# A change to a kernel

A Trainium2 kernel in raw Bass. Each change is traced through the code before it is run; then its result is given, and at the end why.

## The inputs

From the reference program:

~~~python
kernel_name = 'mk_seq_preln_d1_jaxref_r8_30298d'
_drawn_inputs = setup_inputs
def setup_inputs(seed: int=0):
    np.random.seed(seed)
    _w = jnp.asarray
    def _L0_attn_setup():
        import jax, jax.numpy as jnp
        import numpy as np
        D_MODEL = 128
        N_HEADS = 16
        D_HEAD = D_MODEL // N_HEADS
        B, L = (2, 256)
        key = jax.random.key(seed)
        ks = jax.random.split(key, 9)
        s = 1.0 / np.sqrt(D_MODEL)
        inp = {'x': jax.random.normal(ks[0], (B, L, D_MODEL), dtype=jnp.float32)}
        for i, name in enumerate(['wq', 'wk', 'wv', 'wo']):
            inp[name + '_w'] = jax.random.normal(ks[1 + 2 * i], (D_MODEL, D_MODEL), dtype=jnp.float32) * s
            inp[name + '_b'] = jax.random.normal(ks[2 + 2 * i], (D_MODEL,), dtype=jnp.float32) * 0.01
        return inp
    _L0_attn_in = _L0_attn_setup()
    def _L0_ffn_setup():
        import jax, jax.numpy as jnp
        import numpy as np
        NUM_EXPERTS = 8
        TOP_K = 2
        key = jax.random.key(seed)
        ks = jax.random.split(key, 6)
        B, S, D, H, E = (4, 128, 128, 256, NUM_EXPERTS)
        x = jax.random.normal(ks[0], (B, S, D), dtype=jnp.float32)
        Wg = jax.random.normal(ks[1], (D, E), dtype=jnp.float32) * 0.02
        W1 = jax.random.normal(ks[2], (E, D, H), dtype=jnp.float32) * 0.02
        b1 = jax.random.normal(ks[3], (E, H), dtype=jnp.float32) * 0.02
        W2 = jax.random.normal(ks[4], (E, H, D), dtype=jnp.float32) * 0.02
        b2 = jax.random.normal(ks[5], (E, D), dtype=jnp.float32) * 0.02
        return {'x': x, 'Wg': Wg, 'W1': W1, 'b1': b1, 'W2': W2, 'b2': b2}
    _L0_ffn_in = _L0_ffn_setup()
    _d = {'L0_attn_x': _L0_attn_in['x'], 'L0_attn_wq_w': _L0_attn_in['wq_w'], 'L0_attn_wq_b': _L0_attn_in['wq_b'], 'L0_attn_wk_w': _L0_attn_in['wk_w'], 'L0_attn_wk_b': _L0_attn_in['wk_b'], 'L0_attn_wv_w': _L0_attn_in['wv_w'], 'L0_attn_wv_b': _L0_attn_in['wv_b'], 'L0_attn_wo_w': _L0_attn_in['wo_w'], 'L0_attn_wo_b': _L0_attn_in['wo_b'], 'L0_ffn_Wg': _L0_ffn_in['Wg'], 'L0_ffn_W1': _L0_ffn_in['W1'], 'L0_ffn_b1': _L0_ffn_in['b1'], 'L0_ffn_W2': _L0_ffn_in['W2'], 'L0_ffn_b2': _L0_ffn_in['b2']}
    _x0 = _d['L0_attn_x']
    _d['L0_attn_x'] = jax.random.normal(jax.random.fold_in(jax.random.key(seed), 1), (8, 512, 128), dtype=_x0.dtype)
    del _x0
    return _d
def setup_inputs(seed=0):
    import zlib
    import numpy as np
    out = dict(_drawn_inputs(seed))
    spreads = {}
    factors = {'L0_attn_wq_b': 5.877,
     'L0_attn_wk_b': 8.0,
     'L0_attn_wv_b': 8.0,
     'L0_attn_wo_b': 200.0,
     'L0_ffn_Wg': 21.42,
     'L0_ffn_W1': 24.238,
     'L0_ffn_b1': 178.831,
     'L0_ffn_W2': 8.0,
     'L0_ffn_b2': 200.0}
    for name, (base, spread) in spreads.items():
        noise = np.random.default_rng([zlib.crc32(name.encode()), seed]).standard_normal(out[name].shape)
        drawn = base * np.exp(spread * noise) if base else spread * noise
        out[name] = jnp.asarray(drawn.astype(out[name].dtype))
    for name, factor in factors.items():
        out[name] = (out[name] * factor).astype(out[name].dtype)
    return out
~~~

## The kernel

This version passes the check below. Parts that the changes do not touch are left out, as marked.

~~~python
from contextlib import ExitStack
import concourse.bass as bass
from concourse import mybir
ALU = mybir.AluOpType
ACT = mybir.ActivationFunctionType
AX_X = mybir.AxisListType.X
F32 = mybir.dt.float32
BF16 = mybir.dt.bfloat16
I32 = mybir.dt.int32
U32 = mybir.dt.uint32
P = 128
HEADS = 16
DH = P // HEADS
EPS = 1e-5
def wait(eng, sem, value, most=None):
    if isinstance(value, int):
        value = value if most is None else min(value, most)
        if value <= 0:
            return
    eng.wait_ge(sem, value)
# ... lines 21 to 26 left out
def preln_linear_attention_moe(nc, x, w_qkv, b_qkvo, w_o, w_gate, w1, b1, w2, b2, out):
    B, L, D = x.shape
    E, _, H = w1.shape
    T = L // P
    N = B * T
    TOKENS = N * P
    HC = H // P
    OUTER = D * DH
    K = 2
    ROW = D + 2
    REGION = TOKENS + P
    PAD_BLOCK = E * REGION
    NOWHERE = K * TOKENS
    G = 16
    W = 4
    READ = 8
    STATE_AFTER = 7
    BLOCKS = (K * TOKENS + E * (P - 1)) // P
    EARLY = 5
    FIRST = (K * EARLY * L - E * (P - 1)) // P
    FIRST -= FIRST % READ
    REST = BLOCKS - FIRST
    GROUPS = (B - 2, B - 1, B)
    QE = len(GROUPS) * E
    CLOSING = [(b * T, T) for b in range(B - 1)] + [((B - 1) * T + u, T // 2) for u in range(0, T, T // 2)]
# ... lines 52 to 58 stand in the diff
            return ctx.enter_context(nc.sbuf_tensor(name, shape, dt))
        def sem(name):
            return ctx.enter_context(nc.semaphore(name))
        dispatched = nc.dram_tensor("dispatched", [PAD_BLOCK + P, ROW], F32, kind="Internal").ap()
        returned = nc.dram_tensor("returned", [K * TOKENS, D], F32, kind="Internal").ap()
        ident = sb("ident", [P, P])
        causal = sb("causal", [P, P])
        earlier = sb("earlier", [P, P], BF16)
        ones = sb("ones", [P, P], BF16)
        headmask = sb("headmask", [P, P])
        expert_no = sb("expert_no", [P, E])
        region_of = sb("region_of", [1, QE])
        region_h = sb("region_h", [P, E], BF16)
        block_no = sb("block_no", [1, BLOCKS])
        block_row = sb("block_row", [1, BLOCKS])
# ... lines 74 to 84 left out
        w2_sb = sb("w2_sb", [P, HC, E * D])
# ... lines 86 to 88 left out
        b2_parts = sb("b2_parts", [P, E * D], BF16)
# ... lines 90 to 121 left out
        picked = sb("picked", [P, B + 1, T + 1, E], BF16)
        place_of = sb("place_of", [P, T, K, E])
        slot = sb("slot", [P, N * K], I32)
        cnt_i = sb("cnt_i", [1, QE], I32)
        expert_step = sb("expert_step", [1, QE])
        end_row = sb("end_row", [1, E], I32)
        one_row = sb("one_row", [1, QE])
# ... lines 129 to 131 left out
        taken = sb("taken", [1, QE + E])
        n_rest = sb("n_rest", [1, QE])
        end_rest = sb("end_rest", [1, QE])
        start_row = sb("start_row", [1, QE + 1])
        jump = [sb(f"jump{i}", [1, m]) for i, m in enumerate((E, QE))]
        past = [sb("past0", [1, FIRST, E])[:, :, :], bias_bc[0:1, 0:REST * QE // 2].bitcast(BF16).rearrange("p (m e) -> p m e", m=REST)]
        skipped = [sb("skipped0", [1, FIRST, E])[:, :, :], sb("skipped1", [1, REST, QE])[:, :, :]]
        row_f = [sb(f"row_f{i}", [1, m]) for i, m in enumerate((FIRST, REST))]
        expert_f = [sb(f"expert_f{i}", [1, m]) for i, m in enumerate((FIRST, REST))]
        row_at = [sb(f"row_at{i}", [1, m], I32) for i, m in enumerate((FIRST, REST))]
        w1_at = [sb(f"w1_at{i}", [1, m], I32) for i, m in enumerate((FIRST, REST))]
        b1_at = [sb(f"b1_at{i}", [1, m], I32) for i, m in enumerate((FIRST, REST))]
        w2_at = [sb(f"w2_at{i}", [1, m], I32) for i, m in enumerate((FIRST, REST))]
        xt = sb("xt", [P, G, ROW])
        xT = sb("xT", [P, W, P])
        w1_of = sb("w1_of", [P, W, H])
        hT = sb("hT", [P, W, HC, P])
        y_sb = sb("y_sb", [P, G, D])
        ps = ctx.enter_context(nc.psum_tensor("ps", [P, 8, 512], F32))
        ps_run = [ps[:, 2:4, :], ps[:, 4:6, :]]
        ps_qkv = ps[:, 0, 0:3 * D]
        ps_lg = ps[:, 0, 3 * D:3 * D + T * E].rearrange("p (t e) -> p t e", t=T)
        ps_state = ps[:, 1, 0:D]
        ps_expert = ps[:, 1, D:D + E]
        ps_T1 = ps[:, 6, 0:P]
        ps_qT = ps[:, 6, P:2 * P]
        ps_oT = ps[:, 6, 2 * P:3 * P]
        ps_T2 = ps[:, 6, 3 * P:4 * P]
        ps_att = ps[:, 7, 0:P]
        ps_place = ps[:, 7, P:P + T * E].rearrange("p (t e) -> p t e", t=T)
        ps_cnt = ps[0:1, 1, D + E:D + 2 * E]
        ps_cnts = ps[0:1, 1, D + E:D + E + QE]
        ps_qT_last = [ps[:, 0, 0:P], ps[:, 0, P:2 * P]]
# ... lines 165 to 173 stand in the diff
        w_qkv_in, w_o_in, w_g_in, w_ffn = sem("w_qkv_in"), sem("w_o_in"), sem("w_g_in"), sem("w_ffn")
        bias_in, bias_step, bias_done = sem("bias_in"), sem("bias_step"), sem("bias_done")
        eps_done, first_done = sem("eps_done"), sem("first_done")
        stats_raw, stats_done, log1_done, rstd_done, norm_done = sem("stats_raw"), sem("stats_done"), sem("log1_done"), sem("rstd_done"), sem("norm_done")
        xn_done, T1_done, xnT_done = sem("xn_done"), sem("T1_done"), sem("xnT_done")
        qkv_mm, qkv_done, qT_mm, qT_done = sem("qkv_mm"), sem("qkv_done"), sem("qT_mm"), sem("qT_done")
        outer_pool, outer_dve, run_done, kv_done, state_done = sem("outer_pool"), sem("outer_dve"), sem("run_done"), sem("kv_done"), sem("state_done")
# ... lines 181 to 193 left out
        table_done = [sem("first_table_done"), sem("rest_table_done")]
        b2_in, b2_step, b2_done = sem("b2_in"), sem("b2_step"), sem("b2_done")
        xt_in = [sem(f"xt_in{t}") for t in range(G)]
        TX_done, xT_done, w1_done, h_mm, hT_done, y_mm, y_done = (
            sem("TX_done"), sem("xT_done"), sem("w1_done"), sem("h_mm"), sem("hT_done"), sem("y_mm"), sem("y_done"))
        return_done = [sem(f"return_done{t}") for t in range(G)]
# ... lines 200 to 206 left out
        def returns(t, n):
            return (n - t - 1) // G + 1 if n > t else 0
# ... lines 209 to 218 left out
        back_t = returned.rearrange("(b t p k) d -> b p t (k d)", b=B, t=T, k=K)
# ... lines 220 to 232 left out
        def numbers(table, n):
            part, at = (0, n) if n < FIRST else (1, n - FIRST)
            last = min(at + READ, (FIRST, REST)[part])
            return part, table[part][0:1, at:last]
        @block.sync
        def _(sp):
# ... lines 239 to 244 left out
            for b in range(2, B):
# ... lines 246 to 249 left out
            for c in range(HC):
                sp.dma_start(w2_sb[:, c, :].rearrange("p (e d) -> p e d", e=E),
# ... lines 252 to 255 left out
            sp.dma_start(dispatched[PAD_BLOCK:PAD_BLOCK + P, :], padding[:, :]).then_inc(pads_done, 16)
            row_of = {}
            def load_block(n):
                if n == FIRST:
                    sp.wait_ge(end_row_done, 1)
                    for row in read(mybir.EngineType.SP, end_row[0:1, 0:E], PAD_BLOCK):
                        sp.dma_start(dispatched[bass.ds(row, P), :], padding[:, :]).then_inc(pads_done, 16)
                if n % READ == 0:
                    part, at = numbers(row_at, n)
                    sp.wait_ge(table_done[part], 4)
                    row_of.update(enumerate(read(mybir.EngineType.SP, at, PAD_BLOCK), n))
                if n == 0:
                    sp.wait_ge(dispatch_first, 16 * K * T * EARLY)
                if n == FIRST:
                    sp.wait_ge(pads_done, 16 * (E + 1))
                    sp.wait_ge(dispatch_rest, 16 * K * (N - T * EARLY))
                wait(sp, return_done[n % G], 16 * (n // G))
                sp.dma_start(xt[:, n % G, :], dispatched[bass.ds(row_of[n], P), :]).then_inc(xt_in[n % G], 16)
            for n in range(BLOCKS):
                load_block(n)
            for u, (g, tiles) in enumerate(CLOSING):
                b = g // T
                if b + 1 in GROUPS or b == 0:
                    if g % T == 0:
                        for t in range(G):
# ... lines 281 to 285 left out
        def _(pool):
            pool.wait_ge(fills, 1)
            pool.affine_select(out=ident[:, :], in_=ident[:, :], compare_op=ALU.not_equal, fill=1.0,
                               base=0, pattern=[[-1, P]], channel_multiplier=1).then_inc(ident_done, 1)
            pool.wait_ge(fills, N_FILLS)
            pool.affine_select(out=causal[:, :], in_=causal[:, :], compare_op=ALU.is_ge, fill=0.0,
                               base=0, pattern=[[1, P]], channel_multiplier=-1).then_inc(masks_done, 1)
            hm = heads(headmask[:, :])
            pool.affine_select(out=hm, in_=hm, compare_op=ALU.is_ge, fill=0.0,
                               base=0, pattern=[[-DH, HEADS], [0, DH]], channel_multiplier=1).then_inc(masks_done, 1)
            pool.affine_select(out=earlier[:, :], in_=earlier[:, :], compare_op=ALU.is_ge, fill=0.0,
                               base=-1, pattern=[[1, P]], channel_multiplier=-1).then_inc(consts, 1)
            pool.wait_ge(masks_done, 2)
            pool.affine_select(out=hm, in_=hm, compare_op=ALU.is_ge, fill=0.0,
# ... lines 300 to 302 left out
            pool.iota(region_of[:, :], pattern=[[0, len(GROUPS)], [REGION, E]], base=0, channel_multiplier=0,
# ... lines 304 to 308 left out
            def outer_product(g):
# ... lines 310 to 313 left out
                k = heads(qkv[:, g % QKV_RING, D:2 * D]).unsqueeze(2).to_broadcast([P, HEADS, DH, DH])
                v = heads(qkv[:, g % QKV_RING, 2 * D:3 * D]).unsqueeze(3).to_broadcast([P, HEADS, DH, DH])
                pool.tensor_tensor(outer[:, g % OUTER_RING, :].rearrange("p (h b a) -> p h b a", h=HEADS, b=DH), k, v,
                                   ALU.mult).then_inc(outer_pool, 1)
                if g == 0:
                    pool.iota(padding[:, D:ROW].bitcast(I32), pattern=[[0, ROW - D]], base=NOWHERE, channel_multiplier=0).then_inc(consts, 1)
                    pool.iota(block_no[:, :], pattern=[[1, BLOCKS]], base=0, channel_multiplier=0,
                              allow_small_or_imprecise_dtypes=True).then_inc(consts, 1)
                    pool.iota(block_row[:, :], pattern=[[P, BLOCKS]], base=0, channel_multiplier=0,
                              allow_small_or_imprecise_dtypes=True).then_inc(consts, 1)
                    pool.memset(one_row[:, :], 1.0).then_inc(consts, 1)
            def dispatch(g):
# ... lines 326 to 329 left out
                for k in range(K):
                    pool.indirect_dma_start(
                        out=dispatched[:, :], out_offset=bass.IndirectOffsetOnAxis(ap=slot[:, g * K + k:g * K + k + 1], axis=0),
                        in_=rows[:, g, k, :], in_offset=None).then_inc(dispatch_first if g < T * EARLY else dispatch_rest, 16)
            def b2_split(g):
                if g == 3:
                    pool.wait_ge(b2_in, 16)
                    pool.memset(b2_parts[:, :], 0.0).then_inc(b2_step, 1)
                    pool.tensor_copy(b2_high[:, :], b2_bc[:, :]).then_inc(b2_step, 1)
                elif g == 5:
                    pool.wait_ge(b2_step, 2)
                    pool.tensor_tensor(b2_bc[:, :], b2_bc[:, :], b2_high[:, :], ALU.subtract).then_inc(b2_step, 1)
                elif g == 7:
                    pool.wait_ge(b2_step, 3)
                    pool.tensor_copy(b2_middle[:, :], b2_bc[:, :]).then_inc(b2_step, 1)
                elif g == 9:
                    pool.wait_ge(b2_step, 4)
                    pool.wait_ge(outer_pool, 5)
                    pool.tensor_copy(b2_parts[0:1, :], b2_high[0:1, :]).then_inc(b2_done, 1)
                    pool.wait_ge(b2_done, 1)
                    pool.tensor_copy(b2_parts[32:33, :], b2_middle[32:33, :]).then_inc(b2_done, 1)
                    pool.wait_ge(b2_done, 2)
                    pool.tensor_tensor(b2_parts[64:65, :], b2_bc[64:65, :], b2_middle[64:65, :], ALU.subtract).then_inc(b2_done, 1)
                    pool.wait_ge(b2_done, 3)
            def send_back(n):
                wait(pool, y_done, n + 1)
                apart(pool)
                pool.indirect_dma_start(
                    out=returned[:, :], out_offset=bass.IndirectOffsetOnAxis(ap=xt[:, n % G, D:D + 1].bitcast(I32), axis=0),
                    in_=y_sb[:, n % G, :], in_offset=None,
                    bounds_check=K * TOKENS - 1, oob_is_err=False).then_inc(return_done[n % G], 16)
            for s in range(N + 16):
                if s >= 16:
                    dispatch(s - 16)
                if s < N:
                    outer_product(s)
# ... lines 366 to 369 left out
        def _(act):
            act.wait_ge(bias_step, 1)
            for part in range(3):
                act.dma_start(bias_bc[32 * part:32 * part + 1, :], b_qkvo.rearrange("(one n) -> one n", one=1)).then_inc(bias_in, 16)
            act.wait_ge(eps_done, 1)
            act.preload_act_table_set("natural_log_exp_and_others")
            act.activation(first_log[:, :], eps[:, :], ACT.Ln).then_inc(first_done, 1)
            def deviation1(n):
                own = AHEAD[n]
                act.wait_ge(stats_done, own.stop)
                act.activation(log1[:, own.start:own.stop], mv[:, own.start:own.stop, 1], ACT.Ln, bias=eps[:, 0:1]).then_inc(log1_done, 1)
# ... lines 381 to 388 stand in the diff
                               accum_out=mean2[:, g:g + 1]).then_inc(mean2_done, 1)
            def spread2_out(g):
                wait(act, mean2_done, g + 1)
                act.activation(unread[:, 1, :], tile(g), ACT.Square, bias=mean2[:, g:g + 1],
                               accum_out=spread2[:, g:g + 1]).then_inc(spread2_done, 1)
            def variance_log2(g):
# ... lines 395 to 399 left out
            def shift2_out(g):
                wait(act, rstd2_done, g + 1)
                act.activation(norm2[:, g, 1:2], mean2[:, g:g + 1], ACT.Identity, scale=norm2[:, g, 0:1]).then_inc(norm2_done, 1)
            def chosen(g):
# ... lines 404 to 408 left out
                for u in range(T):
                    act.activation(rows[:, g + 1 - T + u, :, D + 1], top[:, u, 0:K], ACT.Identity,
                                   scale=grec[:, u:u + 1]).then_inc(chosen_done, 1)
            def normalize(g):
                wait(act, norm_done, 1 + (g >= AHEAD[1].start) + (g >= AHEAD[2].start))
                wait(act, T1_done, g + 1 - RING)
                act.activation(xn[:, g % RING, :], tile(g), ACT.Identity, bias=norm[:, g, 1:2],
                               scale=norm[:, g, 0:1]).then_inc(xn_done, 1)
            def xnT_out(g):
                wait(act, T1_done, g + 1)
                wait(act, qkv_mm, g + 1 - RING)
                act.activation(xnT[:, g % RING, :], ps_T1, ACT.Identity).then_inc(xnT_done, 1)
            def qkv_out(g):
# ... lines 422 to 427 left out
                act.activation(qkv[:, g % QKV_RING, :], ps_qkv, ACT.Identity).then_inc(qkv_done, 1)
# ... lines 429 to 440 left out
            def rows_out(g):
# ... lines 442 to 446 left out
                act.activation(rows[:, g, :, 0:D], tile(g).unsqueeze(1).to_broadcast([P, K, D]), ACT.Identity,
                               bias=norm2[:, g, 1:2], scale=norm2[:, g, 0:1]).then_inc(rows_done, 1)
            def qT_out(g):
# ... lines 450 to 453 left out
                act.activation(qT[:, g % T, :], ps_qT if g < N - 2 else ps_qT_last[g + 2 - N], ACT.Identity).then_inc(qT_done, 1)
            def oT_out(g):
                wait(act, oT_mm, g + 1)
                wait(act, att_mm, g + 1 - RING)
                act.activation(oT[:, g % RING, :], ps_oT, ACT.Identity).then_inc(oT_done, 1)
            def xn2T_out(g):
                wait(act, T2_done, g + 1)
                wait(act, lg_mm, g + 1 - RING)
                act.activation(xn2T[:, g % RING, :], ps_T2 if g < N - 7 else ps_T2_last[g % 2], ACT.Identity).then_inc(xn2T_done, 1)
            bias_at = {}
            def bias_registers(n):
                if n % READ == 0:
                    part, at = numbers(b1_at, n)
                    act.wait_ge(table_done[part], 3)
                    bias_at.update(enumerate(read(mybir.EngineType.Activation, at, (E - 1) * HC), n))
# ... lines 469 to 475 stand in the diff
                if n == 0:
                    act.wait_ge(w_ffn, (2 + HC) * 16)
                for c in range(HC):
                    act.activation(hT[:, n % W, c, :], ps_h[n % 2][:, c * P:(c + 1) * P], ACT.Relu,
                                   bias=b1_col[:, bass.ds(bias_at[n] + c, 1)]).then_inc(hT_done, 1)
            block_stages = [(1, xT_out), (3, hT_out), (-3, bias_registers)]
# ... lines 482 to 484 left out
            deviation1(0)
# ... lines 486 to 532 left out
        def _(dve):
            dve.memset(bias_bc[:, :], 0.0).then_inc(bias_step, 1)
            dve.memset(eps[:, :], EPS).then_inc(eps_done, 1)
            dve.memset(ident[:, :], 0.0).then_inc(fills, 1)
# ... lines 537 to 541 left out
            dve.memset(ones[:, :], 1.0).then_inc(bias_done, 1)
            dve.memset(bias_parts[:, :], 0.0).then_inc(bias_step, 1)
            dve.memset(picked[:, 0, T, :], 0.0).then_inc(before_done, 1)
            def mean1_out(b):
                own = range(b * T, (b + 1) * T)
                dve.wait_ge(x_in[b], 16)
                for g in own:
                    dve.bn_stats(stats[:, g, :], tile(g)).then_inc(stats_raw, 1)
                for g in own:
                    dve.wait_ge(stats_raw, g + 1)
                    dve.bn_aggr(mv[:, g, :], stats[:, g, :]).then_inc(stats_done, 1)
            def scale1_out(n):
                own = AHEAD[n]
# ... lines 555 to 562 stand in the diff
                dve.tensor_tensor(tile(g), ps_att if g < N - T else ps_att_last[g + T - N], tile(g), ALU.add).then_inc(x2_done, 1)
            def outer_product(g):
                if g % 2 == 0:
                    return
                wait(dve, qkv_done, g + 1)
                wait(dve, run_done, g + 1 - OUTER_RING)
                k = heads(qkv[:, g % QKV_RING, D:2 * D]).unsqueeze(2).to_broadcast([P, HEADS, DH, DH])
                v = heads(qkv[:, g % QKV_RING, 2 * D:3 * D]).unsqueeze(3).to_broadcast([P, HEADS, DH, DH])
                dve.tensor_tensor(outer[:, g % OUTER_RING, :].rearrange("p (h b a) -> p h b a", h=HEADS, b=DH), k, v,
                                  ALU.mult).then_inc(outer_dve, 1)
            def attend(g):
# ... lines 574 to 576 left out
                q = heads(qkv[:, g % QKV_RING, 0:D]).unsqueeze(2).to_broadcast([P, HEADS, DH, DH])
                run = ps_run[g % 2].rearrange("p u f -> p (u f)").rearrange("p (h b a) -> p h b a", h=HEADS, b=DH)
                dve.tensor_tensor(prod[:, g % 2, :].rearrange("p (h b a) -> p h b a", h=HEADS, b=DH), run, q,
                                  ALU.mult).then_inc(prod_done, 1)
            def state_out(g):
# ... lines 582 to 585 left out
                dve.tensor_tensor(state[:, g % T, :], ps_state, headmask[:, :], ALU.mult).then_inc(state_done, 1)
            def attend_sum(g):
                wait(dve, prod_done, g + 1)
                wait(dve, oT_mm, g + 1 - RING)
                dve.tensor_reduce(o_sb[:, g % RING, :], prod[:, g % 2, :].rearrange("p (f a) -> p f a", a=DH),
                                  AX_X, ALU.add).then_inc(o_done, 1)
            def over_e(ap):
                return ap[:, :].unsqueeze(2).to_broadcast([P, T, E])
# ... lines 594 to 598 left out
            def last_shift():
                dve.wait_ge(last_rstd, 1)
                dve.scalar_tensor_tensor(out=norm2[:, N - T:N, 1], in0=mv[:, N - T:N, 0], scalar=-1.0, in1=norm2[:, N - T:N, 0],
                                         op0=ALU.mult, op1=ALU.mult).then_inc(last_norm, 1)
            def softmax_start(g):
# ... lines 604 to 607 left out
                dve.tensor_reduce(gmax[:, :], logits, AX_X, ALU.max).then_inc(gmax_done, 1)
                wait(dve, gmax_done, batches(g))
                dve.tensor_tensor(shifted[:, :, :], logits, over_e(gmax), ALU.subtract).then_inc(shift_done, 1)
            def softmax_end(g):
                if g % T < T - 1:
                    return
                b = g // T
                wait(dve, exp_done, b + 1)
                wait(dve, chosen_done, T * b)
                for u in range(T):
                    dve.max(top[:, u, :], expd[:, u, :]).then_inc(top_done, 1)
                dve.tensor_reduce(gsum[:, :], expd[:, :, :], AX_X, ALU.add).then_inc(gsum_done, 1)
                for u in range(T):
                    wait(dve, top_done, T * b + u + 1)
                    apart(dve)
                    dve.max_index(top_i[:, u, :], top[:, u, :], expd[:, u, :]).then_inc(topi_done, 1)
                wait(dve, topi_done, g + 1)
                wait(dve, expert_done, 1)
                if g + STATE_AFTER < N - 2:
                    wait(dve, kv_done, states(g + STATE_AFTER))
                numbers_e = ps_expert if g + STATE_AFTER < N - 2 else expert_no[:, :]
                dve.tensor_tensor(pick[:, :, :, :], top_i[:, :, 0:K].unsqueeze(3).to_broadcast([P, T, K, E]),
                                  numbers_e.unsqueeze(1).unsqueeze(1).to_broadcast([P, T, K, E]),
                                  ALU.is_equal).then_inc(pick_done, 1)
                wait(dve, gsum_done, b + 1)
                dve.reciprocal(grec[:, :], gsum[:, :]).then_inc(grec_done, 1)
                wait(dve, pick_done, b + 1)
                with nc.allow_low_precision("zero or one is exact in bfloat16"):
                    dve.tensor_reduce(picked[:, b, 0:T, :], pick[:, :, :, :].rearrange("p t k e -> p t e k"),
                                      AX_X, ALU.add).then_inc(picked_done, 1)
                wait(dve, picked_done, b + 1)
                wait(dve, before_done, b + 1)
                with nc.allow_low_precision("whole numbers up to 64 are exact in bfloat16"):
                    dve.tensor_reduce(picked[:, b + 1, T, :], picked[:, b, :, :].rearrange("p t e -> p e t"),
                                      AX_X, ALU.add).then_inc(before_done, 1)
            def places(g):
# ... lines 644 to 647 left out
                dve.tensor_tensor(place_of[:, :, :, :], pick[:, :, :, :], ps_place.unsqueeze(2).to_broadcast([P, T, K, E]),
                                  ALU.mult).then_inc(placeof_done, 1)
                wait(dve, placeof_done, b + 1)
                with nc.allow_low_precision("a single term of each sum is not zero"):
                    dve.tensor_reduce(slot[:, b * T * K:(b + 1) * T * K].rearrange("p (t k) -> p t k", t=T), place_of[:, :, :, :],
                                      AX_X, ALU.add).then_inc(slot_done, 1)
            mean1_out(0)
            scale1_out(0)
            dve.wait_ge(bias_in, 3 * 16)
            dve.tensor_copy(bias_high[:, :], bias_bc[:, :]).then_inc(bias_step, 1)
            dve.wait_ge(bias_step, 3)
            dve.tensor_tensor(bias_rest[:, :], bias_bc[:, :], bias_high[:, :], ALU.subtract).then_inc(bias_step, 1)
            dve.tensor_copy(bias_parts[0:1, :], bias_high[0:1, :]).then_inc(bias_done, 1)
            dve.wait_ge(bias_step, 4)
            dve.tensor_copy(bias_middle[:, :], bias_rest[:, :]).then_inc(bias_step, 1)
            dve.wait_ge(bias_step, 5)
# ... lines 664 to 672 stand in the diff
            steps = 0
            def step(ins):
                nonlocal steps
                steps += 1
                ins.then_inc(table_step, 1)
                dve.wait_ge(table_step, steps)
            def experts_of(i):
# ... lines 680 to 688 stand in the diff
            def first_table():
                dve.wait_ge(consts, N_CONSTS)
                dve.wait_ge(cnt_read, 1)
                step(dve.tensor_scalar(cnt_i[:, 0:E], cnt_i[:, 0:E], P.bit_length() - 1, None, ALU.arith_shift_right))
                step(dve.tensor_copy(n_full[:, :], cnt_i[:, 0:E]))
                step(dve.tensor_tensor_scan(end_full[:, :], one_row[:, 0:E], n_full[:, :], 0.0, ALU.mult, ALU.add))
                step(dve.tensor_scalar(jump[0][:, :], n_full[:, :], -float(P), float(REGION), ALU.mult, ALU.add))
                step(dve.tensor_tensor(past[0], block_no[:, 0:FIRST].unsqueeze(2).to_broadcast([1, FIRST, E]),
# ... lines 697 to 703 stand in the diff
                step(dve.memset(end_first[:, 0:1], 0.0))
                step(dve.tensor_scalar(end_first[:, 1:E + 1], end_full[:, :], float(FIRST), None, ALU.min))
                step(dve.tensor_tensor(taken[:, 0:E], end_first[:, 1:E + 1], end_first[:, 0:E], ALU.subtract))
                step(dve.memset(expert_step[:, :], 1.0))
                for q in range(1, len(GROUPS)):
                    step(dve.memset(expert_step[:, q * E - 1:q * E], float(1 - E)))
                step(dve.memset(start_row[:, QE:QE + 1], float(PAD_BLOCK)))
            def rest_ends():
                dve.wait_ge(cnt_mm, 2)
                dve.tensor_tensor(end_row[:, :], ps_cnts[:, QE - E:QE], region_of[0:1, 0:E], ALU.add).then_inc(end_row_done, 1)
                step(dve.tensor_scalar(cnt_i[:, :], ps_cnts, float(P - 1), None, ALU.add))
                step(dve.tensor_scalar(cnt_i[:, :], cnt_i[:, :], P.bit_length() - 1, None, ALU.arith_shift_right))
# ... lines 716 to 738 stand in the diff
                    part, at = numbers(w1_at, n)
                    dve.wait_ge(table_done[part], 3)
                    w1_from.update(enumerate(read(mybir.EngineType.DVE, at, (E - 1) * H), n))
            def w1_out(n):
                if n == 0:
                    dve.wait_ge(w_ffn, (2 + HC) * 16)
                wait(dve, h_mm, n + 1 - W)
                dve.tensor_copy(w1_of[:, n % W, :], w1_sb[:, bass.ds(w1_from[n], H)]).then_inc(w1_done, 1)
# ... lines 747 to 764 stand in the diff
            for g in range(N - T, N):
                add_residual(g)
                last_statistics(g)
            last_shift()
            softmax_start(N - T - 1)
            softmax_end(N - T - 1)
            places(N - T - 1)
            first_table()
            left_by_first()
            softmax_start(N - 1)
            softmax_end(N - 1)
# ... lines 776 to 787 stand in the diff
                dve.wait_ge(back_in[u], 16)
                dve.tensor_tensor(x2_u, x2_u, y_u[:, :, 0, :], ALU.add).then_inc(first_added, 1)
                dve.wait_ge(first_added, u + 1)
                dve.tensor_tensor(x2_u, x2_u, y_u[:, :, 1, :], ALU.add).then_inc(both_added, 1)
        @block.tensor
        def _(pe):
            def transpose1(g):
# ... lines 795 to 797 left out
                pe.transpose(ps_T1, xn[:, g % RING, :], ident[:, :]).then_inc(T1_done, 1)
                if g == 0:
                    unread(2)
            def project(g):
# ... lines 802 to 810 left out
                pe.matmul(ps_qkv, ones[:, :], bias_parts[:, 0:3 * D], start=False, stop=True).then_inc(qkv_mm, 1)
            def q_transposed(g):
# ... lines 813 to 818 left out
                pe.transpose(ps_qT, qkv[:, g % QKV_RING, 0:D], ident[:, :]).then_inc(qT_mm, 1)
# ... lines 820 to 838 left out
            def o_transposed(g):
# ... lines 840 to 843 left out
                mm = pe.matmul(ps_oT, o_sb[:, g % RING, :], ident[:, :], start=True, stop=(g % T == 0))
# ... lines 845 to 848 left out
            def project_out(g):
# ... lines 850 to 854 left out
                pe.matmul(ps_att, ones[:, :], bias_parts[:, 3 * D:4 * D], start=False, stop=True).then_inc(att_mm, 1)
            def transpose2(g):
# ... lines 857 to 859 left out
                pe.transpose(ps_T2, rows[:, g, 0, 0:D], ident[:, :]).then_inc(T2_done, 1)
# ... lines 861 to 867 left out
            def rank(g):
                if g % T < T - 1:
                    return
                b = g // T
                if b == 0:
                    pe.wait_ge(consts, 4)
                wait(pe, picked_done, b + 1)
                wait(pe, before_done, b + 1)
                wait(pe, x2_done, g + 5, N - T + 1)
                wait(pe, placeof_done, b)
                pe.matmul(ps_place, earlier[:, :], picked[:, b, 0:T, :], start=True, stop=False, skip_group_check=True)
                for u in range(T - 1):
                    pe.matmul(ps_place[:, u + 1:T, :], ones[:, :],
                              picked[:, b, u, :].unsqueeze(1).to_broadcast([P, T - 1 - u, E]),
                              start=False, stop=False, skip_group_check=True)
                pe.matmul(ps_place, ones[:, :], picked[:, b, T, :].unsqueeze(1).to_broadcast([P, T, E]),
                          start=False, stop=False, skip_group_check=True)
                pe.matmul(ps_place, ones[:, :], region_h[:, :].unsqueeze(1).to_broadcast([P, T, E]),
                          start=False, stop=True, skip_group_check=True).then_inc(place_mm, 1)
            def unread(n):
                for _ in range(n):
                    pe.matmul(ps[:, 2, 0:P], ident[:, :], ident[:, :], start=True, stop=True)
            pe.wait_ge(ident_done, 1)
            unread(9)
            def count_first():
                pe.wait_ge(before_done, EARLY + 1)
                pe.wait_ge(state_done, states(N - 3) - 1)
                pe.matmul(ps_cnt, ones[:, 0:1], picked[:, EARLY, T, :], start=True, stop=True).then_inc(cnt_mm, 1)
            def count_groups():
                pe.wait_ge(before_done, B + 1)
                pe.matmul(ps_cnts, ones[:, 0:1], picked[:, GROUPS[0]:B + 1, T, :], start=True, stop=True).then_inc(cnt_mm, 1)
            w2_from = {}
            def registers(n):
                if n % READ == 0:
                    part, at = numbers(w2_at, n)
                    pe.wait_ge(table_done[part], 3)
                    w2_from.update(enumerate(read(mybir.EngineType.PE, at, (E - 1) * D), n))
            def transpose_x(n):
# ... lines 906 to 913 stand in the diff
                wait(pe, hT_done, HC * (n - 1))
                for c in range(HC):
                    mm = pe.matmul(ps_h[n % 2][:, c * P:(c + 1) * P], w1_of[:, n % W, c * P:(c + 1) * P], xT[:, n % W, :],
                                   start=True, stop=True)
                mm.then_inc(h_mm, 1)
            def output(n):
                if n == 0:
# ... lines 921 to 930 stand in the diff
            for s in range(-2, N + 3):
                for lag, stage in tile_stages:
                    if s == N + 2 and stage is sum_state:
                        count_first()
                    if 0 <= s - lag < N:
                        stage(s - lag)
            def last_q_transposed(g):
                wait(pe, qkv_done, N)
                wait(pe, shift_done, batches(N - 2 * T - 1))
                pe.transpose(ps_qT_last[g + 2 - N], qkv[:, g % QKV_RING, 0:D], ident[:, :]).then_inc(qT_mm, 1)
# ... lines 941 to 943 left out
            def last_o_transposed(g):
# ... lines 945 to 948 left out
                mm = pe.matmul(ps_oT, o_sb[:, g % RING, :], ident[:, :], start=True, stop=(g % T == 0))
# ... lines 950 to 954 left out
            def last_project_out(g):
# ... lines 956 to 964 left out
                pe.matmul(att, ones[:, :], bias_parts[:, 3 * D:4 * D], start=False, stop=True).then_inc(att_mm, 1)
            def last_transpose2(g):
# ... lines 967 to 970 left out
                pe.transpose(ps_T2_last[g % 2], rows[:, g, 0, 0:D], ident[:, :]).then_inc(T2_done, 1)
# ... lines 972 to 977 left out
                    wait(pe, state_done, states(N - 1))
                logits = ps_lg if g < N - T else ps_lg_last
                pe.matmul(logits[:, g % T, :], xn2T[:, g % RING, :], wg_sb[:, :], start=True, stop=True).then_inc(lg_mm, 1)
            last_q_transposed(N - 2)
            last_q_transposed(N - 1)
            last_o_transposed(N - 4)
# ... lines 984 to 995 stand in the diff
            last_project_out(N - 1)
            last_transpose2(N - 5)
            last_gate(N - 7)
            last_gate(N - 6)
            last_gate(N - 5)
            last_transpose2(N - 4)
# ... lines 1002 to 1005 left out
            rank(N - T - 1)
# ... lines 1007 to 1009 left out
            rank(N - 1)
# ... lines 1011 to 1038 left out
~~~

## The check

Each version is built for the chip and then run in the instruction-level simulator with its race detector on. The run must end, and the outputs must be finite and agree with the reference within bounds. A version can fail by a data race, a semaphore race, a deadlock, NaN or inf, wrong values, a read of memory that it has not written, or a refusal by the build. The simulator fills memory that was never written with NaN and refuses most reads of bytes that still belong to an earlier tile.

## Change 1, to the kernel above

~~~diff
--- before.py
+++ after.py
@@ -52,7 +52,7 @@
     RING = 4
     OUTER_RING = 4
     QKV_RING = 3 * T
-    AHEAD = [range(0, T), range(T, 2 * T), range(2 * T, N)]
+    AHEAD = [range(0, T), range(T, 3 * T), range(3 * T, N)]
     assert D == P and T == 4 and H == HC * P
     with ExitStack() as ctx:
         def sb(name, shape, dt=F32):
@@ -165,9 +165,9 @@
         ps_att_last = [ps[:, 7, 0:P], ps[:, 5, 0:P], ps[:, 4, 0:P], ps[:, 5, 0:P]]
         ps_T2_last = [ps[:, 2, 0:P], ps[:, 3, 0:P]]
         ps_lg_last = ps[:, 1, 2 * D:2 * D + T * E].rearrange("p (t e) -> p t e", t=T)
-        ps_x = ps[:, 2, 0:P]
+        ps_x = [ps[:, 2, 0:P], ps[:, 0, 0:P]]
         ps_h = [ps[:, 3 + u, 0:H] for u in range(2)]
-        ps_y = ps[:, 5, 0:D]
+        ps_y = [ps[:, 5 + u, 0:D] for u in range(2)]
         passed, fills, ident_done, masks_done, ids_done, consts = (
             sem("passed"), sem("fills"), sem("ident_done"), sem("masks_done"), sem("ids_done"), sem("consts"))
         x_in = [sem(f"x_in{b}") for b in range(B)]
@@ -381,8 +381,8 @@
                 act.wait_ge(log1_done, n + 1)
                 act.activation(norm[:, own.start:own.stop, 0], log1[:, own.start:own.stop], ACT.Exp, scale=-0.5).then_inc(rstd_done, 1)
             def deviations_ahead(g):
-                if g == 1 or g == 4:
-                    deviation1(1 if g == 1 else 2)
+                if g == 2 or g == 9:
+                    deviation1(1 if g == 2 else 2)
             def mean2_out(g):
                 wait(act, x2_done, g + 1)
                 act.activation(unread[:, 0, :], tile(g), ACT.Identity, scale=-1.0 / D,
@@ -469,7 +469,7 @@
             def xT_out(n):
                 wait(act, TX_done, n + 1)
                 wait(act, h_mm, n + 1 - W)
-                act.activation(xT[:, n % W, :], ps_x, ACT.Identity).then_inc(xT_done, 1)
+                act.activation(xT[:, n % W, :], ps_x[n % 2], ACT.Identity).then_inc(xT_done, 1)
             def hT_out(n):
                 wait(act, h_mm, n + 1)
                 wait(act, y_mm, n + 1 - W)
@@ -555,8 +555,11 @@
                 dve.wait_ge(rstd_done, n + 1)
                 dve.scalar_tensor_tensor(out=norm[:, own.start:own.stop, 1], in0=mv[:, own.start:own.stop, 0], scalar=-1.0,
                                          in1=norm[:, own.start:own.stop, 0], op0=ALU.mult, op1=ALU.mult).then_inc(norm_done, 1)
+            def statistics_ahead(g):
+                if 1 <= g <= 4:
+                    mean1_out(g + 3)
             def scales_ahead(g):
-                if g == 0:
+                if g == 5:
                     scale1_out(2)
             def add_residual(g):
                 wait(dve, att_mm, g + 1)
@@ -664,9 +667,9 @@
             dve.tensor_copy(bias_parts[32:33, :], bias_middle[32:33, :]).then_inc(bias_done, 1)
             dve.tensor_tensor(bias_parts[64:65, :], bias_rest[64:65, :], bias_middle[64:65, :], ALU.subtract).then_inc(bias_done, 1)
             mean1_out(1)
+            mean1_out(2)
             scale1_out(1)
-            for b in range(2, B):
-                mean1_out(b)
+            mean1_out(3)
             dve.wait_ge(masks_done, 3)
             dve.wait_ge(consts, 4)
             dve.tensor_copy(ps_expert, expert_no[:, :]).then_inc(expert_done, 1)
@@ -680,9 +683,6 @@
                 dve.tensor_scalar(w1_at[i][:, :], expert_f[i][:, :], float(E - 1), float(H), ALU.min, ALU.mult).then_inc(table_done[i], 1)
                 dve.tensor_scalar(b1_at[i][:, :], expert_f[i][:, :], float(E - 1), float(HC), ALU.min, ALU.mult).then_inc(table_done[i], 1)
                 dve.tensor_scalar(w2_at[i][:, :], expert_f[i][:, :], float(E - 1), float(D), ALU.min, ALU.mult).then_inc(table_done[i], 1)
-            def rows_from(i, m, e):
-                step(dve.tensor_tensor(skipped[i], past[i], jump[i][:, :].unsqueeze(1).to_broadcast([1, m, e]), ALU.mult))
-                step(dve.tensor_reduce(row_f[i][:, :], skipped[i], AX_X, ALU.add))
             def count_first():
                 dve.wait_ge(cnt_mm, 1)
                 dve.tensor_copy(cnt_i[:, 0:E], ps_cnt).then_inc(cnt_read, 1)
@@ -697,7 +697,8 @@
                                        end_full[:, :].unsqueeze(1).to_broadcast([1, FIRST, E]), ALU.is_ge))
                 step(dve.tensor_reduce(expert_f[0][:, :], past[0], AX_X, ALU.add))
                 experts_of(0)
-                rows_from(0, FIRST, E)
+                step(dve.tensor_tensor(skipped[0], past[0], jump[0][:, :].unsqueeze(1).to_broadcast([1, FIRST, E]), ALU.mult))
+                step(dve.tensor_reduce(row_f[0][:, :], skipped[0], AX_X, ALU.add))
                 step(dve.tensor_tensor(row_f[0][:, :], row_f[0][:, :], block_row[:, 0:FIRST], ALU.add))
                 dve.tensor_scalar(row_at[0][:, :], row_f[0][:, :], float(PAD_BLOCK), None, ALU.min).then_inc(table_done[0], 1)
             def left_by_first():
@@ -716,23 +717,33 @@
                 step(dve.tensor_copy(taken[:, E:QE + E], cnt_i[:, :]))
                 step(dve.tensor_tensor(n_rest[:, :], taken[:, E:QE + E], taken[:, 0:QE], ALU.subtract))
                 step(dve.tensor_tensor_scan(end_rest[:, :], one_row[:, :], n_rest[:, :], 0.0, ALU.mult, ALU.add))
-            def rest_experts():
-                with nc.allow_low_precision("zero or one is exact in bfloat16"):
-                    step(dve.tensor_tensor(past[1], block_no[:, 0:REST].unsqueeze(2).to_broadcast([1, REST, QE]),
-                                           end_rest[:, :].unsqueeze(1).to_broadcast([1, REST, QE]), ALU.is_ge))
-                step(dve.tensor_tensor(skipped[1], past[1], expert_step[:, :].unsqueeze(1).to_broadcast([1, REST, QE]), ALU.mult))
-                step(dve.tensor_reduce(expert_f[1][:, :], skipped[1], AX_X, ALU.add))
-                experts_of(1)
-            def rest_rows():
-                step(dve.scalar_tensor_tensor(out=start_row[:, 0:QE], in0=taken[:, 0:QE], scalar=float(P), in1=region_of[:, :],
-                                              op0=ALU.mult, op1=ALU.add))
-                step(dve.tensor_tensor(jump[1][:, :], start_row[:, 1:QE + 1], start_row[:, 0:QE], ALU.subtract))
-                step(dve.scalar_tensor_tensor(out=jump[1][:, :], in0=n_rest[:, :], scalar=-float(P), in1=jump[1][:, :],
-                                              op0=ALU.mult, op1=ALU.add))
-                rows_from(1, REST, QE)
-                step(dve.scalar_tensor_tensor(out=row_f[1][:, :], in0=row_f[1][:, :], scalar=start_row[:, 0:1], in1=block_row[:, 0:REST],
-                                              op0=ALU.add, op1=ALU.add))
-                dve.tensor_scalar(row_at[1][:, :], row_f[1][:, :], float(PAD_BLOCK), None, ALU.min).then_inc(table_done[1], 1)
+            def rest_table(k):
+                if k == 3:
+                    rest_ends()
+                elif k == 5:
+                    with nc.allow_low_precision("zero or one is exact in bfloat16"):
+                        step(dve.tensor_tensor(past[1], block_no[:, 0:REST].unsqueeze(2).to_broadcast([1, REST, QE]),
+                                               end_rest[:, :].unsqueeze(1).to_broadcast([1, REST, QE]), ALU.is_ge))
+                elif k == 7:
+                    step(dve.tensor_tensor(skipped[1], past[1], expert_step[:, :].unsqueeze(1).to_broadcast([1, REST, QE]), ALU.mult))
+                elif k == 9:
+                    step(dve.tensor_reduce(expert_f[1][:, :], skipped[1], AX_X, ALU.add))
+                elif k == 10:
+                    experts_of(1)
+                elif k == 11:
+                    step(dve.scalar_tensor_tensor(out=start_row[:, 0:QE], in0=taken[:, 0:QE], scalar=float(P), in1=region_of[:, :],
+                                                  op0=ALU.mult, op1=ALU.add))
+                    step(dve.tensor_tensor(jump[1][:, :], start_row[:, 1:QE + 1], start_row[:, 0:QE], ALU.subtract))
+                    step(dve.scalar_tensor_tensor(out=jump[1][:, :], in0=n_rest[:, :], scalar=-float(P), in1=jump[1][:, :],
+                                                  op0=ALU.mult, op1=ALU.add))
+                elif k == 13:
+                    step(dve.tensor_tensor(skipped[1], past[1], jump[1][:, :].unsqueeze(1).to_broadcast([1, REST, QE]), ALU.mult))
+                elif k == 15:
+                    step(dve.tensor_reduce(row_f[1][:, :], skipped[1], AX_X, ALU.add))
+                elif k == 17:
+                    step(dve.scalar_tensor_tensor(out=row_f[1][:, :], in0=row_f[1][:, :], scalar=start_row[:, 0:1],
+                                                  in1=block_row[:, 0:REST], op0=ALU.add, op1=ALU.add))
+                    dve.tensor_scalar(row_at[1][:, :], row_f[1][:, :], float(PAD_BLOCK), None, ALU.min).then_inc(table_done[1], 1)
             w1_from = {}
             def registers(n):
                 if n % READ == 0:
@@ -747,18 +758,18 @@
             def y_weighted(n):
                 wait(dve, y_mm, n + 1)
                 wait(dve, return_done[n % G], 16 * (n // G))
-                dve.tensor_scalar(y_sb[:, n % G, :], ps_y, xt[:, n % G, D + 1:D + 2], None, ALU.mult).then_inc(y_done, 1)
+                dve.tensor_scalar(y_sb[:, n % G, :], ps_y[n % 2], xt[:, n % G, D + 1:D + 2], None, ALU.mult).then_inc(y_done, 1)
             block_stages = [(5, y_weighted), (0, w1_out), (-3, registers)]
             tile_stages = [(5, add_residual), (9, softmax_end), (1, attend_sum), (8, softmax_start), (0, attend), (0, scales_ahead),
-                           (9, places), (2, state_out), (-2, outer_product)]
+                           (9, places), (2, state_out), (-2, outer_product), (-2, statistics_ahead)]
             for s in range(-2, N):
                 for lag, stage in tile_stages:
                     if 0 <= s - lag < N:
                         stage(s - lag)
+            softmax_end(N - 2 * T - 1)
             count_first()
             state_out(N - 2)
             add_residual(N - 5)
-            softmax_end(N - 2 * T - 1)
             attend_sum(N - 1)
             state_out(N - 1)
             places(N - 2 * T - 1)
@@ -776,12 +787,7 @@
             places(N - 1)
             for k in range(-3, BLOCKS + 5):
                 block_step(block_stages, k)
-                if k == 6:
-                    rest_ends()
-                elif k == 9:
-                    rest_experts()
-                elif k == 12:
-                    rest_rows()
+                rest_table(k)
             for u, (g, tiles) in enumerate(CLOSING):
                 x2_u = x_sb[:, g * D:(g + tiles) * D].rearrange("p (t d) -> p t d", t=tiles)
                 y_u = back[:, g * K * D:(g + tiles) * K * D].rearrange("p (t k d) -> p t k d", t=tiles, k=K)
@@ -906,8 +912,8 @@
                 if n == 0:
                     pe.wait_ge(prod_done, N)
                 pe.wait_ge(xt_in[n % G], 16 * (n // G + 1))
-                wait(pe, xT_done, n)
-                pe.transpose(ps_x, xt[:, n % G, 0:D], ident[:, :]).then_inc(TX_done, 1)
+                wait(pe, xT_done, n - 1)
+                pe.transpose(ps_x[n % 2], xt[:, n % G, 0:D], ident[:, :]).then_inc(TX_done, 1)
             def hidden(n):
                 wait(pe, xT_done, n + 1)
                 wait(pe, w1_done, n + 1)
@@ -921,10 +927,10 @@
                     pe.wait_ge(w_ffn, (2 + HC) * 16)
                     pe.wait_ge(b2_done, 3)
                 wait(pe, hT_done, HC * (n + 1))
-                wait(pe, y_done, n)
+                wait(pe, y_done, n - 1)
                 for c in range(HC):
-                    pe.matmul(ps_y, hT[:, n % W, c, :], w2_sb[:, c, bass.ds(w2_from[n], D)], start=(c == 0), stop=False)
-                pe.matmul(ps_y, ones[:, :], b2_parts[:, bass.ds(w2_from[n], D)], start=False, stop=True).then_inc(y_mm, 1)
+                    pe.matmul(ps_y[n % 2], hT[:, n % W, c, :], w2_sb[:, c, bass.ds(w2_from[n], D)], start=(c == 0), stop=False)
+                pe.matmul(ps_y[n % 2], ones[:, :], b2_parts[:, bass.ds(w2_from[n], D)], start=False, stop=True).then_inc(y_mm, 1)
             block_stages = [(2, hidden), (0, transpose_x), (4, output), (-3, registers)]
             tile_stages = [(3, running_sums), (11, gate), (5, q_transposed), (7, o_transposed), (5, sum_state), (-1, project),
                            (-2, transpose1), (10, transpose2), (7, project_out), (12, rank)]
@@ -984,12 +990,12 @@
             last_state(N - 2)
             last_project_out(N - 4)
             last_o_transposed(N - 3)
+            rank(N - 2 * T - 1)
             last_state(N - 1)
             last_project_out(N - 3)
             last_transpose2(N - 7)
             last_gate(N - 8)
             last_o_transposed(N - 2)
-            rank(N - 2 * T - 1)
             last_project_out(N - 2)
             last_transpose2(N - 6)
             last_o_transposed(N - 1)
~~~

### Trace

1. The hunks in order.
 - `AHEAD` becomes tiles 0..3, 4..11, 12..31 (N = 8·4 = 32).
 - `ps_x` becomes banks 2 and 0; `ps_y` becomes banks 5 and 6.
 - `deviations_ahead` triggers at g = 2 and 9 instead of 1 and 4 (ACT; `log1`, `norm`, `log1_done`, `rstd_done`).
 - `xT_out` reads `ps_x[n % 2]`.
 - `statistics_ahead` is new (DVE; `stats`, `mv`, `stats_done`); `scales_ahead` moves from g = 0 to g = 5.
 - The DVE prologue does batches 1, 2, `scale1_out(1)`, then 3.
 - `rows_from` is inlined; `rest_experts` and `rest_rows` become `rest_table(k)` over k = 3..17.
 - `y_weighted` reads `ps_y[n % 2]`.
 - DVE `softmax_end(23)` moves before `count_first`.
 - PE `transpose_x` and `output` relax their waits by one and pick a bank.
 - PE `rank(23)` moves before `last_state(31)`.

2. Statistics coverage. Are all 32 tiles aggregated once, in order? The prologue does `mean1_out(0)`, (1), (2), (3). The stage has lag -2, so s=-1 gives g=1 and `mean1_out(4)`; s=2 gives g=4 and `mean1_out(7)`. s=-2 gives g=0 and nothing; g=5 nothing. Batches 0..7 appear once each and ascending, so `dve.wait_ge(stats_raw, g + 1)` keeps its meaning and `stats_done` reaches 32 at s=2.

3. Second range. `deviation1(1)` waits `stats_done` ≥ `own.stop` = 12, which batches 0..2 give in the prologue, before `scale1_out(1)` blocks on `rstd_done` 2. On ACT the request comes at `deviations_ahead(2)`. `normalize(0..3)` needs `norm_done` 1 only, from `scale1_out(0)`. `project` needs the bias parts, which DVE writes before this point. Thus the ACT work for the first tiles needs no DVE instruction after `scale1_out(1)`. `normalize(4)` waits `norm_done` 2, as `AHEAD[1].start` is 4.

4. Third range, a possible cycle. DVE at s=5 runs `add_residual(0)`, `attend_sum(4)`, `attend(5)`, then `scale1_out(2)`, waiting `rstd_done` 3. ACT `deviation1(2)` needs `stats_done` 32, available from s=2. What does DVE need to reach s=5's scale? `add_residual(0)` needs `project_out(0)` at PE s=7, which follows `transpose1(9)`: `normalize(9)`, needing only `norm_done` 2. `attend(5)` needs `running_sums(5)`, first at PE s=8, still behind `transpose1(9)`. Tile 12 is transposed at PE s=10, so nothing of the third range is needed first. The ACT stage list is among the left-out lines, but request and scale both moved by five tiles (4 to 9, 0 to 5), so their distance is unchanged. The printed lines show no cycle.

5. Do ACT reads of `mv[:, 4:12, 1]` meet DVE writes? DVE is then writing tiles 12 and later, other elements. `last_statistics` reaches tiles 28..31 long after DVE waited `rstd_done` 3, which follows the ACT read through `log1_done`.

6. `ps_x`, bank recycling. `transpose_x(0)` and (1): `wait(pe, xT_done, n - 1)` has value -1 and 0, returning at once. n=2 waits 1, the read of block 0 from bank 2; n=3 waits 2, block 1 from bank 0; n=70 waits 69, block 68, same bank 2. So a writer and ACT's read of the other block sit in different banks, and the same bank is guarded. The 128 fp32 columns fit one bank.

7. Earlier owners of bank 0, since `transpose_x(1)` no longer waits on ACT. They are `ps_qkv`, `ps_lg` and `ps_qT_last`. Could DVE's read of batch 6 logits (`ps_lg` for g < 28) still run? `softmax_start(27)` and `softmax_end(27)` stand before `first_table()`; `softmax_end` waits `exp_done` 7, which depends on `shift_done`. SP issues the block loads only after `sp.wait_ge(table_done[part], 4)`, and PE waits `xt_in[n % G]`. That chain orders the DVE reads. ACT's `qT_out(31)` reads bank 0; the `qT` it writes feeds the last attention outputs, then `att_mm`, `add_residual(31)` and the same table chain. The PE wait on `qT_done` lies in left-out lines, but `att_mm` 32 is needed by DVE ahead of the table.

8. `ps_y`: `output(n)` waits `y_done` n-1. n=1 waits nothing and takes bank 6; n=2 waits 1, the read of block 0 in bank 5; n=70 waits 69, block 68. Bank 6 held `ps_T1`, `ps_qT`, `ps_oT` and old `ps_T2`; its last reader is ACT `oT_out(31)`, whose `oT` feeds the last projection, closed by the same `att_mm` 32 chain. Each accumulation opens with `start=(c == 0)` in its own bank, and the Trainium skill's PSUM page limits a clear to that bank and the quadrants written. The two alternating groups cannot clear each other. `ps_h` keeps banks 3 and 4.

9. `rest_table`. `block_step` at k=3 has done `w1_out(3)`, waiting `h_mm` 0. `rest_ends` then waits `cnt_mm` 2. PE's `count_groups` needs `before_done` 9, given by `softmax_end(31)` before the block loop; its call site is left out. Old k=6, new k=3: if it were called after PE's `hidden(4)` (PE k=6, needing `w1_done` 5), DVE would hang. Nothing printed puts it there.

10. Values through the table: every DVE producer of a value that a later table step reads is in `step`, which waits for its own increment, so block work between them breaks nothing. `experts_of(1)` at k=10 reads `expert_f[1]` of k=9; `skipped[1]` is rewritten at k=13 after its reduce at k=9; `start_row` column 24 is set in `left_by_first`; `jump[1]` of k=11 feeds k=13. `past[1]` from k=5 remains intact to k=13. The formulas match the removed ones.

11. Is the table in time? FIRST = (5120-1016)//128 = 32, BLOCKS = 71, REST = 39. `registers(32)` runs at k=29; the table ends at k=17. SP needs `row_at[1]` at n=32, and blocks 16..31 need returns of 0..15 only, independent of it. DVE through k=17 needs `h_mm` 14 and `y_mm` 13, all from the first part. No cycle.

12. `softmax_end(23)` before `count_first`. b=5; 23+7 = 30 is not below 30, so `expert_no` is used and no `kv_done` is awaited. `softmax_start(23)` ran at s=31, its gate at PE s=34. It waits `exp_done` 6 and `chosen_done` 20. In the loop `softmax_end(g)` follows `add_residual(g+4)`; now `add_residual(27)` comes after. A deadlock would come if ACT put `mean2_out(27)` ahead of the exponent of batch 5. That ACT order is in left-out lines; the exponent needs DVE s=31 and `mean2_out(27)` a later instruction.

13. PE `count_first` waits `before_done` 6, given by `softmax_end(19)` at s=28, so the count mapping is unaffected: slot `picked[:, 5, T, :]` is written there. DVE `state_out(29)`, in the loop, follows PE's `sum_state(29)`, hence DVE's later bank 1 read meets no such write. Whether `last_state(30)` awaits `cnt_read` is left out; if so, PE waits longer without a printed cycle.

14. `rank(23)` early: waits `picked_done` 6, `before_done` 6, `x2_done` 28, `placeof_done` 5. `add_residual(27)` follows `state_out(30)`, fed by `last_state(30)`, which stays ahead of the rank; `att_mm` 28 comes from the loop. `places(19)` ran at s=28. So no later PE instruction is needed by these DVE steps. Bank 7: `x2_done` 28 closes the read of tile 27, and `add_residual(28)` comes after `places(23)`, which needs the rank result. The start flag clears bits, not the finished tile 28 data.

15. Weighing. No race, bank conflict or wrong index shows. The riskiest new access is `transpose_x(1)` into bank 0, closed by `pe.wait_ge(xt_in[n % G], 16 * (n // G + 1))` behind the DVE table. The remaining doubt is a deadlock through unseen ACT order (steps 4, 12) or the `count_groups` site (step 9). The forecast is a pass.

Verdict before the run: it passes the check (chance of passing: 77 in 100).

### Result

The version passed the check. It also gave the right result on a Trainium2 chip.

## Why change 1 passed

A near version deadlocked:

~~~text
DeadlockException: Deadlock detected!
simulate(): machine quiescent with 5 timeline(s) still parked — deadlock:
  Core 0: PE waits for ACT, ACT waits for DVE, DVE waits for PE.
  Core 0: PE is stuck at I-5811 (EventSemaphore, just before kernel.py:804): xn_done (Sem128) is 8 and must be >= 9. ACT I-1605 (Activation, kernel.py:415) would add 1, but comes 1 instruction after I-1604, where ACT is stuck; 23 more instructions would add to it.
  Core 0: ACT is stuck at I-1604 (EventSemaphore, just before kernel.py:415): norm_done (Sem127) is 2 and must be >= 3. DVE I-4150 (TensorScalarPtr, kernel.py:556) would add 1, but comes 8 instructions after I-4136, where DVE is stuck.
[cut]
~~~

From that version to this one:

~~~diff
--- before.py
+++ after.py
@@ -53,5 +53,5 @@
     OUTER_RING = 4
     QKV_RING = 3 * T
-    AHEAD = [range(0, T), range(T, 2 * T), range(2 * T, N)]
+    AHEAD = [range(0, T), range(T, 3 * T), range(3 * T, N)]
     assert D == P and T == 4 and H == HC * P
     with ExitStack() as ctx:
@@ -668,7 +668,7 @@
             dve.tensor_tensor(bias_parts[64:65, :], bias_rest[64:65, :], bias_middle[64:65, :], ALU.subtract).then_inc(bias_done, 1)
             mean1_out(1)
+            mean1_out(2)
             scale1_out(1)
-            for b in range(2, 4):
-                mean1_out(b)
+            mean1_out(3)
             dve.wait_ge(masks_done, 3)
             dve.wait_ge(consts, 4)
~~~

The easiest break is the third normalisation range, because DVE now issues `scale1_out(2)` only at tile 5. The code's rule: ACT may not need `norm_done` 3 before PE has issued what DVE's queue needs ahead of that scale. Two lags fix this: `attend(5)` needs `running_sums(5)`, issued at PE s=8, and `add_residual(0)` needs `project_out(0)`, at PE s=7.

The line that keeps it right is `AHEAD = [range(0, T), range(T, 3 * T), range(3 * T, N)]`. `normalize(12)` is the first to need `norm_done` 3, and `transpose1(12)` belongs to PE s=10.

The near version's last range starts at `2 * T` = 8. Its message fits: `xn_done` is 8 and must be 9, so PE is at `transpose1(8)`, s=6; ACT has `norm_done` 2 and needs 3; DVE is stuck 8 instructions before the increment. The message is cut before it names DVE's wait; likely it is `attend(4)`, whose `running_sums(4)` comes only at PE s=7.

The second hunk goes with the first: `scale1_out(1)` needs `rstd_done` 2, ACT first needs `stats_done` 12, so `mean1_out(2)` must precede it. That range without that move was not run.

The trace in hindsight. Step 4 decided it: it walked the very cycle the near version met, with `transpose1(12)` at PE s=10 against `running_sums(5)` at s=8. Step 3 closed the companion risk, `stats_done` 12 before `scale1_out(1)`. One sentence of step 5 is false: while ACT reads `mv[:, 4:12, 1]`, DVE is not writing tiles 12 and later, because it waits for `rstd_done` 2 in `scale1_out(1)` and `mean1_out(3)` comes after that; the step's conclusion of no conflict holds. The other steps show no error against the printed lines. The counts recompute: FIRST 32, BLOCKS 71, REST 39, and `before_done` 6 from `softmax_end(19)`.

Steps 4 and 12 rested partly on ACT's stage order, step 9 on the call site of `count_groups`, step 13 on `last_state`, and step 7 on the `qT_done` wait, all left out. The pass settles these doubts in the simulator, and the chip result was right too.

To carry over. When a scale is computed later in one engine's staged loop, find the first tile that needs it and check that every stage the scale's engine runs earlier is fed by work the other engines issue before that tile; also check that statistics cover a widened range before its scale is awaited.
